# A change to a kernel

A Trainium2 kernel in Tile for eight cores. Each change is traced through the code before it is run; then its result is given, and at the end why.

## The inputs

From the reference program:

~~~python
kernel_name = 'mk_seq_preln_d1_jaxref_r2_aa6592'
_drawn_inputs = setup_float32
def setup_float32(seed: int=0):
    np.random.seed(seed)
    _w = jnp.asarray
    def _L0_attn_setup():
        import jax, jax.numpy as jnp
        import numpy as np
        BATCH, SEQ, D_MODEL = (4, 1024, 512)
        D_STATE, D_CONV = (16, 4)
        def _silu(u):
            return u * jax.nn.sigmoid(u)
        key = jax.random.key(0)
        ks = jax.random.split(key, 6)
        s = 0.02
        x = jax.random.normal(ks[0], (BATCH, SEQ, D_MODEL), jnp.float32)
        in_proj_w = jax.random.normal(ks[1], (2 * D_MODEL, D_MODEL), jnp.float32) * s
        conv_w = jax.random.normal(ks[2], (D_MODEL, D_CONV), jnp.float32) * s
        conv_b = jax.random.normal(ks[3], (D_MODEL,), jnp.float32) * s
        x_proj_w = jax.random.normal(ks[4], (2 * D_STATE + 1, D_MODEL), jnp.float32) * s
        A_log = jnp.log(jnp.broadcast_to(jnp.arange(1, D_STATE + 1, dtype=jnp.float32), (D_MODEL, D_STATE)))
        D_param = jnp.ones((D_MODEL,), jnp.float32)
        out_proj_w = jax.random.normal(ks[5], (D_MODEL, D_MODEL), jnp.float32) * s
        return {'x': x, 'in_proj_w': in_proj_w, 'conv_w': conv_w, 'conv_b': conv_b, 'x_proj_w': x_proj_w, 'A_log': A_log, 'D_param': D_param, 'out_proj_w': out_proj_w}
    _L0_attn_in = _L0_attn_setup()
    def _L0_ffn_setup():
        import jax, jax.numpy as jnp
        import numpy as np
        TOP_K = 2
        EPS = 1e-10
        key = jax.random.key(0)
        k1, k2, k3, k4 = jax.random.split(key, 4)
        B, S, H, E = (4, 1024, 512, 8)
        tokens = jax.random.normal(k1, (B, S, H), dtype=jnp.float32)
        router_w = jax.random.normal(k2, (E, H), dtype=jnp.float32) * (1.0 / np.sqrt(H))
        router_b = jax.random.normal(k3, (E,), dtype=jnp.float32) * 0.01
        expert_weights = jax.random.normal(k4, (E, H, H), dtype=jnp.float32) * (1.0 / np.sqrt(H))
        return {'tokens': tokens, 'router_w': router_w, 'router_b': router_b, 'expert_weights': expert_weights}
    _L0_ffn_in = _L0_ffn_setup()
    _d = {'L0_attn_x': _L0_attn_in['x'], 'L0_attn_in_proj_w': _L0_attn_in['in_proj_w'], 'L0_attn_conv_w': _L0_attn_in['conv_w'], 'L0_attn_conv_b': _L0_attn_in['conv_b'], 'L0_attn_x_proj_w': _L0_attn_in['x_proj_w'], 'L0_attn_A_log': _L0_attn_in['A_log'], 'L0_attn_D_param': _L0_attn_in['D_param'], 'L0_attn_out_proj_w': _L0_attn_in['out_proj_w'], 'L0_ffn_router_w': _L0_ffn_in['router_w'], 'L0_ffn_router_b': _L0_ffn_in['router_b'], 'L0_ffn_expert_weights': _L0_ffn_in['expert_weights']}
    _x0 = _d['L0_attn_x']
    _d['L0_attn_x'] = jax.random.normal(jax.random.fold_in(jax.random.key(0), 1), (8, 1024, 512), dtype=_x0.dtype)
    del _x0
    return _d
def setup_float32(seed=0):
    import zlib
    import numpy as np
    out = dict(_drawn_inputs(seed))
    spreads = {'L0_attn_D_param': (1.0, 0.6)}
    factors = {'L0_attn_in_proj_w': 2.886,
     'L0_attn_conv_w': 3.533,
     'L0_attn_conv_b': 3.38,
     'L0_attn_x_proj_w': 8.0,
     'L0_attn_A_log': 8.0,
     'L0_attn_out_proj_w': 2.727}
    for name, (base, spread) in spreads.items():
        noise = np.random.default_rng([zlib.crc32(name.encode()), seed]).standard_normal(out[name].shape)
        drawn = base * np.exp(spread * noise) if base else spread * noise
        out[name] = jnp.asarray(drawn.astype(out[name].dtype))
    for name, factor in factors.items():
        out[name] = (out[name] * factor).astype(out[name].dtype)
    return out
def setup_inputs():
    return {k: jnp.asarray(v).astype(jnp.bfloat16) for k, v in setup_float32(0).items()}
~~~

## The kernel

This version passes the check below.

~~~python
from contextlib import ExitStack
from concourse import mybir, bass
import concourse.tile as tile
from concourse.libnrt import PhysicalAddress, logical_to_physical_core_id, get_dma_mask_from_physical
BF = mybir.dt.bfloat16
F32 = mybir.dt.float32
U32 = mybir.dt.uint32
ALU = mybir.AluOpType
AF = mybir.ActivationFunctionType
ET = mybir.EngineType
L, D, NS, NE, DT = 1024, 512, 16, 8, 4
CHUNKS = [384, 384, 256]
PIECES = [3, 3, 1, 1]
LA, LAG, NDBD, NH, STAG = 9, 8, 32, 6, 12
LM = max(CHUNKS)
LN_EPS = 1e-5
EPS = 1e-10
def input_shard_spec():
    return {"L0_attn_x": (("core_a", "core_b", "hbm"), None, None)}
def route(arm, r_src, r_dst):
    base = arm.logical - arm.logical % 8
    s = logical_to_physical_core_id(base + r_src, arm.node_id_4)
    d = logical_to_physical_core_id(base + r_dst, arm.node_id_4)
    pa = PhysicalAddress.from_phys(d, node_id=arm.node_id_4)
    return pa, get_dma_mask_from_physical(s, d)
class Streams:
    def __init__(self):
        self.items = []
    def add(self, gen, delay=1):
        self.items.append([gen, delay])
    def tick(self):
        for it in list(self.items):
            it[1] -= 1
            if it[1] <= 0:
                try:
                    it[1] = next(it[0]) or 1
                except StopIteration:
                    self.items.remove(it)
    def drain(self, n=2000):
        while self.items:
            self.tick()
            n -= 1
            assert n, "streams stuck"
class Banks:
    def __init__(self, pool):
        self.pool, self.tags, self.live = pool, ["mm"], 0
    def free(self):
        return self.live < 2 * len(self.tags)
    def take(self, shape, dtype=F32):
        self.live += 1
        tag = self.tags[0]
        self.tags = self.tags[1:] + [tag]
        return self.pool.tile(shape, dtype, name=tag, tag=tag, bufs=2)
    def drop(self):
        self.live -= 1
def kernel(tc, ins, outs):
    nc = tc.nc
    V, A, P, T, S = nc.vector, nc.scalar, nc.gpsimd, nc.tensor, nc.sync
    x_in = ins["L0_attn_x"]
    out = outs[0]
    NCH = len(CHUNKS)
    NL = L // 128
    starts = [sum(CHUNKS[:i]) for i in range(NCH)]
    with (
        tc.sbuf_pool(name="const", bufs=1) as cp,
        tc.sbuf_pool(name="work", bufs=1) as wp,
        tc.psum_pool(name="psum", bufs=1) as pp,
        tc.tile_pool(name="dram", bufs=1, space=bass.MemoryType.DRAM) as dp,
    ):
        def w_tile(shape, dtype, name, bufs):
            return wp.tile(shape, dtype, name=name, tag=name, bufs=bufs)
        resp = [cp.tile([128, n, D], BF, name=f"x{i}") for i, n in enumerate(PIECES)]
        xt = res = [resp[i][:, j] for i, n in enumerate(PIECES) for j in range(n)]
        win = cp.tile([128, DT, 2 * D], BF, name="win")
        cw = cp.tile([128, DT, 4], BF, name="cw")
        cb = cp.tile([128, DT], BF, name="cb")
        alog = cp.tile([128, DT, NS], BF, name="alog")
        dpar = cp.tile([128, DT], BF, name="dpar")
        wxr = cp.tile([33, D], BF, name="wxr")
        wo = cp.tile([128, DT, D], BF, name="wo")
        rwr = cp.tile([NE, D], BF, name="rwr")
        rb = cp.tile([1, NE], BF, name="rb")
        wexp = cp.tile([128, NE, DT, D], BF, name="wexp")
        ident = cp.tile([128, 128], BF, name="ident")
        identf = cp.tile([128, 128], F32, name="identf")
        ones = cp.tile([128, 128], BF, name="ones")
        epst = cp.tile([128, 1], F32, name="epst")
        iota = cp.tile([128, 2, NE], F32, name="iota")
        carry = cp.tile([128, DT, NS], BF, name="carry")
        cbf = cp.tile([128, DT], F32, name="cbf")
        nega = cp.tile([128, DT, NS], F32, name="nega")
        cdiag = cp.tile([128, DT, 4, 128], BF, name="cdiag")
        ddiag = cp.tile([128, DT, 128], BF, name="ddiag")
        wx = cp.tile([128, DT, 33], BF, name="wx")
        rw = cp.tile([128, DT, NE], BF, name="rw")
        mhi = cp.tile([128, DT, NE], BF, name="mhi")
        mlo = cp.tile([128, DT, NE], BF, name="mlo")
        srep = cp.tile([128, NE], F32, name="srep")
        rbrep = cp.tile([128, NE], F32, name="rbrep")
        xrh = cp.tile([128, NL, NE], BF, name="xrh")
        xrl = cp.tile([128, NL, NE], BF, name="xrl")
        xs = cp.tile([128, DT, 4 + LM], BF, name="xs")
        banks = Banks(pp)
        bg = Streams()
        st = [dict() for _ in CHUNKS]
        live = {}
        x2live, kpos, moeq = [0], [0], [0]
        def load_x(t):
            S.dma_start(out=xt[t], in_=x_in[0, t * 128:(t + 1) * 128, :])
        def early_loads():
            for t in range(CHUNKS[0] // 128):
                load_x(t)
            S.dma_start_transpose(win[:, :, 0:D], ins["L0_attn_in_proj_w"][0:D, :])
            S.dma_start(out=wxr[:], in_=ins["L0_attn_x_proj_w"][:, :])
            S.dma_start(out=cw[:], in_=ins["L0_attn_conv_w"].rearrange("(t p) k -> p t k", p=128))
            with nc.allow_non_contiguous_dma(reason="small per-channel vectors"):
                S.dma_start(out=cb[:], in_=ins["L0_attn_conv_b"].rearrange("(t p) -> p t", p=128))
                S.dma_start(out=dpar[:], in_=ins["L0_attn_D_param"].rearrange("(t p) -> p t", p=128))
            S.dma_start(out=alog[:], in_=ins["L0_attn_A_log"].rearrange("(t p) n -> p t n", p=128))
            S.dma_start_transpose(win[:, :, D:2 * D], ins["L0_attn_in_proj_w"][D:2 * D, :])
            for t in range(CHUNKS[0] // 128, NL):
                load_x(t)
        lt = {}
        def late_loads():
            S.dma_start_transpose(wo[:], ins["L0_attn_out_proj_w"][:, :])
            lt["won"] = w_tile([128, DT, D], BF, "xe", 3)
            S.dma_start(out=lt["won"][:], in_=ins["L0_attn_out_proj_w"].rearrange("(t p) d -> p t d", p=128))
            S.dma_start(out=rwr[:], in_=ins["L0_ffn_router_w"][:, :])
            S.dma_start(out=rb[:], in_=ins["L0_ffn_router_b"].rearrange("(o e) -> o e", o=1))
            for h in range(2):
                lt["xT", h] = w_tile([128, DT, L // 2], BF, "xe", 3)
                S.dma_start_transpose(lt["xT", h][:], x_in[0, h * (L // 2):(h + 1) * (L // 2), :])
            for e in range(NE):
                S.dma_start(out=wexp[:, e], in_=ins["L0_ffn_expert_weights"][e].rearrange("(t p) d -> p t d", p=128))
        def early_consts():
            A.preload_act_table_set("natural_log_exp_and_others")
            P.memset(ident[:], 0.0)
            P.affine_select(out=ident[:], in_=ident[:], compare_op=ALU.not_equal, fill=1.0, base=0,
                            pattern=[[-1, 128]], channel_multiplier=1)
            P.memset(epst[:], LN_EPS)
            P.memset(ones[:], 1.0)
            P.memset(xs[:, :, 0:4], 0.0)
            for e in range(NE):
                P.memset(iota[:, :, e:e + 1], float(e))
            P.tensor_copy(identf[:], ident[:])
        def diag_consts():
            for dt in range(DT):
                P.affine_select(out=cdiag[:, dt], in_=cw[:, dt].unsqueeze(2).to_broadcast([128, 4, 128]),
                                compare_op=ALU.is_equal, fill=0.0, base=0, pattern=[[0, 4], [-1, 128]], channel_multiplier=1)
            P.affine_select(out=ddiag[:], in_=dpar[:].unsqueeze(2).to_broadcast([128, DT, 128]),
                            compare_op=ALU.is_equal, fill=0.0, base=0, pattern=[[0, DT], [-1, 128]], channel_multiplier=1)
        spare = []
        def spin(n):
            for _ in range(0 if x2live[0] > CHUNKS[-1] // 128 else n):
                T.matmul(spare[-1], ident[:], ident[:], start=True, stop=True)
        def need_bank():
            while not banks.free():
                yield 1
        def setup_router():
            yield from need_bank()
            ps = banks.take([128, DT, NE], BF)
            for dt in range(DT):
                T.transpose(ps[:, dt], rwr[:, dt * 128:(dt + 1) * 128], ident[0:NE, 0:NE])
            yield 1
            A.copy(rw[:], ps[:])
            banks.drop()
            yield 2
            yield from need_bank()
            ps = banks.take([128, DT + 2, NE])
            for dt in range(DT):
                for ot in range(DT):
                    T.matmul(ps[:, dt], lt["won"][:, ot, dt * 128:(dt + 1) * 128], rw[:, ot], start=ot == 0, stop=ot == DT - 1)
            for dt in range(DT):
                T.matmul(ps[:, DT], ones[:], rw[:, dt], start=dt == 0, stop=dt == DT - 1)
            T.matmul(ps[:, DT + 1], ones[0:1, :], rb[:], start=True, stop=True)
            yield 2
            A.copy(mhi[:], ps[:, 0:DT])
            A.copy(srep[:], ps[:, DT])
            A.copy(rbrep[:], ps[:, DT + 1])
            yield 1
            V.tensor_tensor(mlo[:], ps[:, 0:DT], mhi[:], ALU.subtract)
            banks.drop()
            yield 1
            yield from need_bank()
            ps = banks.take([128, NL, NE])
            for t in range(NL):
                h, o = divmod(t, NL // 2)
                for dt in range(DT):
                    T.matmul(ps[:, t], lt["xT", h][:, dt, o * 128:(o + 1) * 128], rw[:, dt], start=dt == 0, stop=dt == DT - 1)
                if t % 2:
                    yield 1
            yield 1
            A.copy(xrh[:], ps[:])
            yield 2
            V.tensor_tensor(xrl[:], ps[:], xrh[:], ALU.subtract)
            banks.drop()
        def head(c):
            first = c == 0
            Lc, l0 = CHUNKS[c], starts[c]
            NT = Lc // 128
            s = st[c]
            mv = w_tile([128, NT, 2], F32, "mv", 2)
            r = w_tile([128, NT], F32, "rstd", 2)
            for t in range(NT):
                bs = w_tile([128, 6], F32, "bs", 4)
                V.bn_stats(bs[:], xt[l0 // 128 + t])
                V.bn_aggr(mv[:, t], bs[:])
                yield 1
            yield 1
            while live.get("hold"):
                yield 1
            A.activation(r[:], mv[:, :, 1], AF.Ln, bias=epst[:])
            A.activation(r[:], r[:], AF.Exp, scale=-0.5)
            if first:
                A.preload_act_table_set("silu_and_others")
            yield 1
            xnT = w_tile([128, DT, Lc], BF, "xnT", 1)
            tps, xns = {}, {}
            for t in range(NT + 2):
                if t < NT:
                    xns[t] = w_tile([128, D], BF, "xn", 3)
                    V.tensor_scalar(xns[t][:], xt[l0 // 128 + t], mv[:, t, 0:1], r[:, t:t + 1], ALU.subtract, ALU.mult)
                if 1 <= t <= NT:
                    yield from need_bank()
                    if first:
                        spin(8)
                    tps[t - 1] = banks.take([128, DT, 128], BF)
                    for dt in range(DT):
                        T.transpose(tps[t - 1][:, dt], xns[t - 1][:, dt * 128:(dt + 1) * 128], ident[:])
                if t >= 2:
                    (V.tensor_copy if first and t % 2 else A.copy)(xnT[:, :, (t - 2) * 128:(t - 1) * 128], tps[t - 2][:])
                    banks.drop()
                yield 1
            if first:
                V.tensor_copy(cbf[:], cb[:])
                ps = banks.take([128, DT, 64], BF)
                for dt in range(DT):
                    T.transpose(ps[:, dt, 0:33], wxr[:, dt * 128:(dt + 1) * 128], ident[0:33, 0:33])
                V.tensor_copy(wx[:], ps[:, :, 0:33])
                banks.drop()
            else:
                Lp = CHUNKS[c - 1]
                V.tensor_copy(xs[:, :, 0:4], xs[:, :, Lp:Lp + 4])
            pend = None
            def evac():
                et, ps = pend
                (V.tensor_copy if first and et % 2 else A.copy)(xs[:, et, 4:4 + Lc], ps[:])
                banks.drop()
            def proj(off):
                yield from need_bank()
                ps = banks.take([128, Lc])
                for dt in range(DT):
                    T.matmul(ps[:], win[:, dt, off:off + 128], xnT[:, dt], start=dt == 0, stop=dt == DT - 1)
                    if dt == 1 and not first:
                        yield 1
                return ps
            for et in range(DT):
                ps = yield from proj(et * 128)
                if pend:
                    evac()
                pend = (et, ps)
                yield 1
            evac()
            yield 1
            xc = s["xc"] = w_tile([128, DT, Lc], BF, "xc", 3)
            zs = s["zs"] = w_tile([128, DT, Lc], BF, "zs", 3)
            def conv(et):
                yield from need_bank()
                ps = banks.take([128, Lc])
                for k in range(4):
                    T.matmul(ps[:], cdiag[:, et, k], xs[:, et, 1 + k:1 + k + Lc], start=k == 0, stop=k == 3)
                A.activation(xc[:, et], ps[:], AF.Silu, bias=cbf[:, et:et + 1])
                banks.drop()
            def zproj(et):
                yield from need_bank()
                ps = banks.take([128, Lc])
                for dt in range(DT):
                    T.matmul(ps[:], win[:, dt, D + et * 128:D + (et + 1) * 128], xnT[:, dt], start=dt == 0, stop=dt == DT - 1)
                A.activation(zs[:, et], ps[:], AF.Silu)
                banks.drop()
            def silus(fs):
                while live.get("hold"):
                    yield 1
                live["hold"] = True
                A.preload_act_table_set("silu_and_others")
                for f in fs:
                    for et in range(DT):
                        yield from f(et)
                        yield 1
                A.preload_act_table_set("natural_log_exp_and_others")
                live["hold"] = False
            if first:
                for et in range(DT):
                    yield from conv(et)
                A.preload_act_table_set("natural_log_exp_and_others")
                s["zgate"] = lambda: silus([zproj])
            else:
                yield from silus([conv, zproj])
            yield 1
            yield from need_bank()
            pr = banks.take([128, NT, 33])
            for t in range(NT):
                for dt in range(DT):
                    T.matmul(pr[:, t], xc[:, dt, t * 128:(t + 1) * 128], wx[:, dt], start=dt == 0, stop=dt == DT - 1)
            yield 1
            sq, sa = w_tile([128, NT, 1], F32, "sq", 2), w_tile([128, NT, 1], F32, "sa", 2)
            A.activation(sa[:], pr[:, :, 32:33], AF.Abs)
            A.activation(sa[:], sa[:], AF.Exp, scale=-1.0)
            A.activation(sa[:], sa[:], AF.Ln, bias=1.0)
            yield 2
            yield from need_bank()
            pc = banks.take([NS, Lc])
            for dt in range(DT):
                T.matmul(pc[:], wx[:, dt, NS:2 * NS], xc[:, dt], start=dt == 0, stop=dt == DT - 1)
            yield 1
            V.scalar_tensor_tensor(sq[:], pr[:, :, 32:33], 0.0, sa[:], ALU.max, ALU.add)
            dB = s["dB"] = w_tile([128, NS, NT], BF, "dB", 3)
            V.tensor_tensor(dB[:].rearrange("p n t -> p t n"), pr[:, :, 0:NS], sq[:].to_broadcast([128, NT, NS]), ALU.mult)
            banks.drop()
            ct = w_tile([NS, Lc], BF, "ct", 1)
            A.copy(ct[:], pc[:])
            banks.drop()
            cd = dp.tile([NS, Lc], BF, name=f"cd{c}")
            S.dma_start(out=cd[:], in_=ct[:])
            s["cd"], s["crep"] = cd, []
            bg.add(dbd_stream(c))
            bg.add(crep_stream(c))
            if first:
                bg.tick()
            yield 1
            yield from need_bank()
            dr = banks.take([128, Lc])
            for t in range(NT):
                T.matmul(dr[:, t * 128:(t + 1) * 128], sq[:, t].to_broadcast([128, 128]), identf[:], start=True, stop=True)
            xcT = s["xcT"] = w_tile([128, NT, D], BF, "xcT", 3)
            s["yg"] = w_tile([128, DT, Lc], BF, "yg", 2)
            def xtr(t):
                ps = banks.take([128, DT, 128], BF)
                for dt in range(DT):
                    T.transpose(ps[:, dt], xc[:, dt, t * 128:(t + 1) * 128], ident[:])
                return ps
            def xcp(t, ps):
                (V.tensor_copy if first else A.copy)(xcT[:, t], ps[:].rearrange("p a b -> p (a b)"))
                banks.drop()
            if first:
                A.activation(nega[:], alog[:], AF.Exp)
                V.tensor_scalar(nega[:], nega[:], -1.0, None, ALU.mult)
            yield 1
            o = 0 if first else 1
            dl = s["dl"] = w_tile([128, o + Lc], F32, "dl", 3)
            if o:
                A.mul(dl[:, 0:1], epst[:], 0.0)
            A.copy(dl[:, o:o + Lc], dr[:])
            banks.drop()
            yield 1
            for t in range(NT):
                yield from need_bank()
                ps = xtr(t)
                yield 1
                xcp(t, ps)
            s["ready"] = True
        def crep_stream(c):
            s = st[c]
            for n in range(0, NS, 2):
                while c and live.get("crepfree", 0) <= (c - 1) * 8 + n // 2 - 2:
                    yield 1
                cr = w_tile([128, 2, CHUNKS[c]], BF, "crep", 10)
                for j in range(2):
                    S.dma_start(out=cr[:, j], in_=s["cd"][n + j:n + j + 1, :].to_broadcast([128, CHUNKS[c]]))
                s["crep"].append(cr)
                if c:
                    yield 1
            if c == 0:
                late_loads()
        def dbd_stream(c):
            s = st[c]
            s["dbd"] = {}
            NT = CHUNKS[c] // 128
            for n in range(NS):
                while c * NS + n - NDBD >= live.get("dbdfree", 0):
                    yield 1
                db = w_tile([128, NT, 128], BF, "dbd", NDBD)
                P.affine_select(out=db[:], in_=s["dB"][:, n, :].unsqueeze(2).to_broadcast([128, NT, 128]),
                                compare_op=ALU.is_equal, fill=0.0, base=0,
                                pattern=[[0, NT], [-1, 128]], channel_multiplier=1)
                s["dbd"][n] = db
                if n >= 5 or c:
                    left = 64 * c - kpos[0] - 6
                    yield max(1, min(4, left // (NS - n))) if c else 1
        KEYS = [(c, dt, n) for c in range(NCH) for dt in range(DT) for n in range(NS)]
        NK = len(KEYS)
        def bgen(k):
            if k >= NK:
                return
            c, dt, n = KEYS[k]
            s, Lc = st[c], CHUNKS[c]
            while n not in s["dbd"]:
                bg.tick()
            b = live["b", k] = pp.tile([128, 512], F32, name="b", tag="b", bufs=2)
            o = 1 if c else 0
            if c:
                T.matmul(b[:, 0:1], ident[:], carry[:, dt, n:n + 1], start=True, stop=True)
            for t in range(Lc // 128):
                T.matmul(b[:, o + t * 128:o + (t + 1) * 128], s["xcT"][:, t, dt * 128:(dt + 1) * 128], s["dbd"][n][:, t], start=True, stop=True)
            if c == 0 and not banks.live:
                spare[0] = b[:, 384:512]
                spin(1)
            if dt == DT - 1:
                live["dbdfree"] = c * NS + n + 1
        daq = []
        def da_flush():
            for _ in range(2):
                if daq and not live.get("hold"):
                    da(daq.pop(0))
        def da(k):
            if k >= NK:
                return
            c, dt, n = KEYS[k]
            W = CHUNKS[c] + (c > 0)
            dA = live["dA", k] = w_tile([128, W], F32, "dA", LA + 2)
            A.activation(dA[:], st[c]["dl"][:, 0:W], AF.Exp, scale=nega[:, dt, n:n + 1])
        def scan(k):
            c, dt, n = KEYS[k]
            Lc = CHUNKS[c]
            if n % 2 == 0:
                live["h", k // 2] = live["hs", k // 2] = w_tile([128, 2, Lc + (c > 0)], BF, "h", NH)
            h = live["h", k // 2]
            W = Lc + (c > 0)
            V.tensor_tensor_scan(h[:, n % 2], live.pop(("dA", k))[:], live.pop(("b", k))[:, 0:W], 0.0, ALU.mult, ALU.add)
        def save(k):
            c, dt, n = KEYS[k]
            if n % 2 and c < NCH - 1:
                A.copy(carry[:, dt, n - 1:n + 1], live["hs", k // 2][:, :, CHUNKS[c] - (c == 0)])
            live.pop(("hs", k // 2), None)
        def hmul(k):
            c, dt, n = KEYS[k]
            hc = live["hc", k // 2] = w_tile([128, 2, CHUNKS[c]], BF, "hc", NH)
            E = V if k == NK - 1 else P
            E.tensor_tensor(hc[:], live.pop(("h", k // 2))[:, :, (c > 0):], st[c]["crep"][n // 2][:], ALU.mult)
            if dt == DT - 1:
                live["crepfree"] = c * 8 + n // 2 + 1
        def ysum(k):
            if not 0 <= k < NK:
                return
            c, dt, n = KEYS[k]
            if n == 0:
                live["y", c, dt] = pp.tile([128, CHUNKS[c]], F32, name="y", tag="y", bufs=2)
                T.matmul(live["y", c, dt][:], ddiag[:, dt], st[c]["xc"][:, dt], start=True, stop=False)
            y = live["y", c, dt]
            T.matmul(y[:], ident[:], live["hc", k // 2][:, n % 2], start=False, stop=n == NS - 1)
            if n == NS - 1:
                live["gate"] = (c, dt)
        def gate():
            if "gate" in live:
                c, dt = live.pop("gate")
                V.tensor_tensor(st[c]["yg"][:, dt], live.pop(("y", c, dt))[:], st[c]["zs"][:, dt], ALU.mult)
                if dt == DT - 1:
                    bg.add(post(c), 2)
        def chain(c, t, tail):
            s = st[c]
            gt = starts[c] // 128 + t
            ts = slice(t * 128, (t + 1) * 128)
            sm = lambda n, name, d=F32: w_tile([128, n], d, name, 3)
            while x2live[0] >= 2 and not tail:
                yield 1
            x2live[0] += 1
            xtag = "y" if tail else "x2"
            x2 = pp.tile([128, D], F32, name=xtag, tag=xtag, bufs=2)
            T.matmul(x2[:], ident[:], xt[gt], start=True, stop=False)
            for dt in range(DT):
                T.matmul(x2[:], s["yg"][:, dt, ts], wo[:, dt], start=False, stop=dt == DT - 1)
            yield 1
            yield from need_bank()
            lg = banks.take([128, NE])
            T.matmul(lg[:], ident[:], xrh[:, gt], start=True, stop=False)
            T.matmul(lg[:], ident[:], xrl[:, gt], start=False, stop=False)
            for dt in range(DT):
                T.matmul(lg[:], s["yg"][:, dt, ts], mhi[:, dt], start=False, stop=False)
                T.matmul(lg[:], s["yg"][:, dt, ts], mlo[:, dt], start=False, stop=dt == DT - 1)
            if tail:
                spin(16)
            yield 2
            bs, mv = w_tile([128, 6], F32, "bs2", 3), sm(2, "mv2")
            V.bn_stats(bs[:], x2[:])
            V.bn_aggr(mv[:], bs[:])
            yield 1
            while live.get("hold"):
                yield 1
            r, nmr, lt1, lgs = sm(1, "r2"), sm(1, "nmr"), sm(NE, "lt1"), sm(NE, "lgs")
            A.activation(r[:], mv[:, 1:2], AF.Ln, bias=epst[:])
            V.scalar_tensor_tensor(lt1[:], srep[:], mv[:, 0:1], lg[:], ALU.mult, ALU.subtract, reverse1=True)
            banks.drop()
            A.activation(r[:], r[:], AF.Exp, scale=-0.5)
            yield 1
            V.scalar_tensor_tensor(nmr[:], mv[:, 0:1], -1.0, r[:], ALU.mult, ALU.mult)
            V.scalar_tensor_tensor(lgs[:], lt1[:], r[:], rbrep[:], ALU.mult, ALU.add)
            yield 1
            xn = w_tile([128, D], BF, "xn2", 2)
            A.activation(xn[:], x2[:], AF.Identity, bias=nmr[:], scale=r[:])
            m8, ix, negm = sm(8, "m8"), sm(8, "ix", U32), sm(1, "negm")
            V.max(m8[:], lgs[:])
            if tail:
                spin(12)
            yield 1
            A.mul(negm[:], m8[:, 0:1], -1.0)
            V.max_index(ix[:], m8[:], lgs[:])
            yield from need_bank()
            tp = banks.take([128, DT, 128], BF)
            for ht in range(DT):
                T.transpose(tp[:, ht], xn[:, ht * 128:(ht + 1) * 128], ident[:])
            while live.get("hold"):
                yield 1
            ex, sz, e2 = sm(NE, "ex"), sm(2, "sz"), sm(2, "e2")
            A.activation(ex[:], lgs[:], AF.Exp, bias=negm[:], accum_out=sz[:, 1:2])
            A.activation(e2[:], m8[:, 0:2], AF.Exp, bias=negm[:], accum_out=sz[:, 0:1])
            mk = w_tile([128, 2, NE], F32, "mk", 3)
            yield 1
            V.tensor_tensor(mk[:], iota[:], ix[:, 0:2].unsqueeze(2).to_broadcast([128, 2, NE]), ALU.is_equal)
            xnT = w_tile([128, DT, 128], BF, "xn2T", 2)
            A.copy(xnT[:], tp[:])
            banks.drop()
            yield 1
            s_, Z = sz[:, 0:1], sz[:, 1:2]
            dm, g, cc, cf = sm(2, "dm"), sm(1, "g"), sm(2, "cc2"), sm(NE, "cf", BF)
            V.scalar_tensor_tensor(dm[:, 0:1], Z, EPS, s_, ALU.mult, ALU.add)
            V.scalar_tensor_tensor(dm[:, 1:2], dm[:, 0:1], EPS, s_, ALU.mult, ALU.max)
            yield 1
            V.reciprocal(dm[:], dm[:])
            if tail:
                spin(12)
            V.tensor_scalar(g[:], dm[:, 0:1], s_, EPS, ALU.mult, ALU.mult)
            V.tensor_scalar(cc[:], e2[:], dm[:, 1:2], None, ALU.mult)
            yield 1
            V.scalar_tensor_tensor(cc[:], cc[:], g[:], cc[:], ALU.mult, ALU.add)
            V.tensor_tensor(mk[:], mk[:], cc[:].unsqueeze(2).to_broadcast([128, 2, NE]), ALU.mult)
            yield 1
            V.tensor_tensor(cf[:], mk[:, 0], mk[:, 1], ALU.add)
            yield 1
            cr = w_tile([128, NE, 128], BF, "cr", 2)
            def crmm(hf):
                ps = banks.take([128, 4, 128])
                for j in range(4):
                    e = hf * 4 + j
                    T.matmul(ps[:, j], cf[:, e:e + 1].to_broadcast([128, 128]), ident[:], start=True, stop=True)
                return ps
            xes = []
            bg.add(moe(c, t, x2, xes, tail), 1)
            for hf in range(2):
                yield from need_bank()
                ps = crmm(hf)
                yield 1
                A.copy(cr[:, hf * 4:(hf + 1) * 4], ps[:])
                banks.drop()
                yield 1
                xe = w_tile([128, 4, DT, 128], BF, "xe", 3)
                V.tensor_tensor(xe[:], xnT[:].unsqueeze(1).to_broadcast([128, 4, DT, 128]),
                                cr[:, hf * 4:(hf + 1) * 4].unsqueeze(2).to_broadcast([128, 4, DT, 128]), ALU.mult)
                xes.append(xe)
        def moe(c, t, x2, xes, tail):
            gt = starts[c] // 128 + t
            step = 4 if tail else 2
            while moeq[0] != gt:
                yield 1
            for i0 in range(0, NE * DT, step):
                while i0 // (4 * DT) >= len(xes):
                    yield 1
                for i in range(i0, i0 + step):
                    e, ht = divmod(i, DT)
                    T.matmul(x2[:], xes[e // 4][:, e % 4, ht], wexp[:, e, ht], start=False,
                             stop=i == NE * DT - 1, skip_group_check=True)
                yield 1
            moeq[0] += 1
            yield 1
            A.copy(res[gt], x2[:])
            x2live[0] -= 1
            i = next(i for i in range(len(PIECES)) if pstart[i] + PIECES[i] > gt)
            if gt == pstart[i] + PIECES[i] - 1:
                gather(i)
        def post(c):
            tail = c == NCH - 1
            if tail:
                spare.append(pp.tile([128, 128], F32, name="b", tag="b", bufs=2)[:])
            for t in range(CHUNKS[c] // 128):
                bg.add(chain(c, t, tail), 1 + t * (3 if tail else STAG))
            yield 1
        pstart = [sum(PIECES[:i]) for i in range(len(PIECES))]
        recv = [dp.tile([7, 128, n, D], BF, name=f"recv{i}") for i, n in enumerate(PIECES)]
        link = []
        def gather(i):
            cc = link[0]
            rows = slice(pstart[i] * 128, (pstart[i] + PIECES[i]) * 128)
            for arm in tc.SwitchCoreId([ET.Pool, ET.SP], n=128):
                rank = arm.logical % 8
                if rank:
                    pa, mask = route(arm, rank, 0)
                    cc.remote_dma(recv[i][rank - 1], resp[i][:], remote_sem=cc.sems[i],
                                  pid=pa.pnc, routing_id=pa.rid, dma_engine_mask=mask)
                else:
                    if i == 0:
                        cc.wait_entry_barrier(synchronizes=[])
                    S.dma_start(out=out[0, rows, :].rearrange("(t p) f -> p t f", p=128), in_=resp[i][:])
                    n = sum(bin(route(arm, r, 0)[1]).count("1") for r in range(1, 8))
                    cc.wait_inc(cc.sems[i], n, acquire=[recv[i][:]])
                    for r in range(7):
                        S.dma_start(out=out[r + 1, rows, :].rearrange("(t p) f -> p t f", p=128), in_=recv[i][r])
        with tc.manual_schedule(engines={ET.Activation, ET.DVE, ET.PE, ET.Pool, ET.SP}), ExitStack() as stack:
            early_loads()
            early_consts()
            spare.append(pp.tile([128, 128], F32, name="b", tag="b", bufs=2)[:])
            spin(44)
            diag_consts()
            banks.tags = ["mm", "x2", "y"]
            for _ in head(0):
                pass
            while banks.tags[0] != "mm":
                banks.tags = banks.tags[1:] + banks.tags[:1]
            banks.tags = ["mm"]
            def zg():
                yield from st[0]["zgate"]()
                s0done.append(1)
            s0done = []
            def heads():
                while not s0done:
                    yield 1
                for c in range(1, NCH):
                    while c > 2 and KEYS[min(kpos[0], NK - 1)][0] < c - 2:
                        yield 1
                    yield from head(c)
            bg.add(zg(), 12)
            bg.add(setup_router(), 16)
            bg.add(heads(), 15)
            bgen(0)
            for k in range(LA):
                da(k)
            for k in range(NK + LAG + 1):
                if k < NK:
                    c, dt, n = KEYS[k]
                    kpos[0] = k
                    if k == 48:
                        link.append(stack.enter_context(tc.collective(
                            replica_groups=[list(range(8))], shared_outs=[t[:] for t in recv], sems=len(PIECES))))
                    if k + LA < NK:
                        cl = KEYS[k + LA][0]
                        while not st[cl].get("ready"):
                            bg.tick()
                    bgen(k + 1)
                    daq.append(k + LA)
                    da_flush()
                    while ("dA", k) not in live:
                        bg.tick()
                        da_flush()
                    scan(k)
                    if k % 2 == 0 and k:
                        save(k - 1)
                    if n % 2 == 1:
                        hmul(k)
                ysum(k - LAG)
                if k % 16 != (NS - 1 + LAG) % 16 or k >= NK:
                    if k % 16 == (NS + 1 + LAG) % 16 or k >= NK:
                        gate()
                if k < NK + 2:
                    bg.tick()
            bg.drain()
~~~

## The check

Each version is built for the chip and then run in the instruction-level simulator with its race detector on. The run must end, and the outputs must be finite and agree with the reference within bounds. A version can fail by a data race, a semaphore race, a deadlock, NaN or inf, wrong values, a read of memory that it has not written, or a refusal by the build. The simulator fills memory that was never written with NaN and refuses most reads of bytes that still belong to an earlier tile. Tile gives a tile its slot at its first write; tiles of one tag take their slots in the order in which the code first writes them, while other ready work may be reordered; a deadlock over slots is found when the kernel is built.

## Change 1, to the kernel above

~~~diff
--- before.py
+++ after.py
@@ -11,7 +11,7 @@
 L, D, NS, NE, DT = 1024, 512, 16, 8, 4
 CHUNKS = [384, 384, 256]
 PIECES = [3, 3, 1, 1]
-LA, LAG, NDBD, NH, STAG = 9, 8, 32, 6, 12
+LA, LAG, NDBD, NH, STAG = 12, 8, 28, 6, 12
 LM = max(CHUNKS)
 LN_EPS = 1e-5
 EPS = 1e-10
@@ -104,6 +104,7 @@
         bg = Streams()
         st = [dict() for _ in CHUNKS]
         live = {}
+        daq = []
         x2live, kpos, moeq = [0], [0], [0]
         def load_x(t):
             S.dma_start(out=xt[t], in_=x_in[0, t * 128:(t + 1) * 128, :])
@@ -153,6 +154,8 @@
         def spin(n):
             for _ in range(0 if x2live[0] > CHUNKS[-1] // 128 else n):
                 T.matmul(spare[-1], ident[:], ident[:], start=True, stop=True)
+        def lag(n):
+            yield n + min(4, (len(daq) + 1) // 2)
         def need_bank():
             while not banks.free():
                 yield 1
@@ -213,7 +216,7 @@
             A.activation(r[:], r[:], AF.Exp, scale=-0.5)
             if first:
                 A.preload_act_table_set("silu_and_others")
-            yield 1
+            yield from lag(1)
             xnT = w_tile([128, DT, Lc], BF, "xnT", 1)
             tps, xns = {}, {}
             for t in range(NT + 2):
@@ -286,7 +289,7 @@
                 for f in fs:
                     for et in range(DT):
                         yield from f(et)
-                        yield 1
+                        yield 1 + et % 2
                 A.preload_act_table_set("natural_log_exp_and_others")
                 live["hold"] = False
             if first:
@@ -307,7 +310,7 @@
             A.activation(sa[:], pr[:, :, 32:33], AF.Abs)
             A.activation(sa[:], sa[:], AF.Exp, scale=-1.0)
             A.activation(sa[:], sa[:], AF.Ln, bias=1.0)
-            yield 2
+            yield from lag(1)
             yield from need_bank()
             pc = banks.take([NS, Lc])
             for dt in range(DT):
@@ -362,9 +365,9 @@
         def crep_stream(c):
             s = st[c]
             for n in range(0, NS, 2):
-                while c and live.get("crepfree", 0) <= (c - 1) * 8 + n // 2 - 2:
-                    yield 1
-                cr = w_tile([128, 2, CHUNKS[c]], BF, "crep", 10)
+                while c and live.get("crepfree", 0) <= c * 8 + n // 2 - 9:
+                    yield 1
+                cr = w_tile([128, 2, CHUNKS[c]], BF, "crep", 9)
                 for j in range(2):
                     S.dma_start(out=cr[:, j], in_=s["cd"][n + j:n + j + 1, :].to_broadcast([128, CHUNKS[c]]))
                 s["crep"].append(cr)
@@ -407,7 +410,6 @@
                 spin(1)
             if dt == DT - 1:
                 live["dbdfree"] = c * NS + n + 1
-        daq = []
         def da_flush():
             for _ in range(2):
                 if daq and not live.get("hold"):
@@ -491,7 +493,7 @@
             V.scalar_tensor_tensor(lt1[:], srep[:], mv[:, 0:1], lg[:], ALU.mult, ALU.subtract, reverse1=True)
             banks.drop()
             A.activation(r[:], r[:], AF.Exp, scale=-0.5)
-            yield 1
+            yield from lag(1)
             V.scalar_tensor_tensor(nmr[:], mv[:, 0:1], -1.0, r[:], ALU.mult, ALU.mult)
             V.scalar_tensor_tensor(lgs[:], lt1[:], r[:], rbrep[:], ALU.mult, ALU.add)
             yield 1
@@ -501,7 +503,7 @@
             V.max(m8[:], lgs[:])
             if tail:
                 spin(12)
-            yield 1
+            yield from lag(1)
             A.mul(negm[:], m8[:, 0:1], -1.0)
             V.max_index(ix[:], m8[:], lgs[:])
             yield from need_bank()
@@ -513,6 +515,7 @@
             ex, sz, e2 = sm(NE, "ex"), sm(2, "sz"), sm(2, "e2")
             A.activation(ex[:], lgs[:], AF.Exp, bias=negm[:], accum_out=sz[:, 1:2])
             A.activation(e2[:], m8[:, 0:2], AF.Exp, bias=negm[:], accum_out=sz[:, 0:1])
+            yield from lag(1)
             mk = w_tile([128, 2, NE], F32, "mk", 3)
             yield 1
             V.tensor_tensor(mk[:], iota[:], ix[:, 0:2].unsqueeze(2).to_broadcast([128, 2, NE]), ALU.is_equal)
@@ -551,7 +554,10 @@
                 yield 1
                 A.copy(cr[:, hf * 4:(hf + 1) * 4], ps[:])
                 banks.drop()
-                yield 1
+                yield from lag(1)
+                while live.get("xe", 0) >= 3:
+                    yield 1
+                live["xe"] = live.get("xe", 0) + 1
                 xe = w_tile([128, 4, DT, 128], BF, "xe", 3)
                 V.tensor_tensor(xe[:], xnT[:].unsqueeze(1).to_broadcast([128, 4, DT, 128]),
                                 cr[:, hf * 4:(hf + 1) * 4].unsqueeze(2).to_broadcast([128, 4, DT, 128]), ALU.mult)
@@ -568,6 +574,8 @@
                     e, ht = divmod(i, DT)
                     T.matmul(x2[:], xes[e // 4][:, e % 4, ht], wexp[:, e, ht], start=False,
                              stop=i == NE * DT - 1, skip_group_check=True)
+                if (i0 + step) % (4 * DT) == 0:
+                    live["xe"] -= 1
                 yield 1
             moeq[0] += 1
             yield 1
~~~

### Trace

**Step 1, the diff in order.**
- Constants: LA 9→12 makes tag "dA" 14 deep instead of 11. NDBD 32→28 sets tag "dbd" and its wait.
- `daq` moves up, before the first generator that can read it. New `lag(n)` yields n + min(4, (len+1)//2).
- head: the yield after `rstd` and the yield after `sa` become `lag(1)`. silus yields 1 + et % 2.
- crep_stream: new wait bound, tag "crep" 10→9. The old `daq = []` is removed.
- chain: four waits become or gain `lag(1)`, and a gate on `live["xe"]` precedes each "xe" tile. moe decrements it every 16 matmuls.

**Step 2, names.** `daq` is one list and never rebound, so `lag` and `da_flush` see the same object. `live["xe"]` is set by the chain before moe can find `xes` non-empty. `i0 + step` hits 16 and 32 for step 2 and for step 4, so there are two decrements per chain, matching two tiles.

**Step 3, space.** Bytes per partition, padded to 32. Const: 8192 (x) + 8192 (win) + 32768 (wexp) + 4096 (wo) + 4096 (cdiag) + 3104 (xs) + 5664 (others) = 66112. Work: xe 12288, head smalls 256+128+288+768, xnT 3072, xn 3072, xc 9216, zs 9216, xcT 9216, yg 6144, dl 4704, crep 9×1536 = 13824, dbd 28×768 = 21504, dA 14×1568 = 21952, h 9408, hc 9216, chain smalls 1728, xn2 2048, xn2T 2048, cr 4096; sum 144192. Total 210304, which is 96 more than before. The Trainium skill's SBUF page gives about 208 KiB usable. It fits by about 2,500.

**Step 4, dA slots.** At k the newest tile is at most k+12, and scan(k-1) has been emitted. Tiles k..k+12 are 13, against 14 slots. The backlog flush of two never passes k+12, because entries are appended one per k.

**Step 5, dbd.** Tile m = 16c+n reuses the slot of m-28. `while c * NS + n - NDBD >= dbdfree` passes only when dbdfree ≥ m-27, so tile m-28 has had its dt 3 reader emitted. c=1, n=12 needs dbdfree 1, set by bgen(48). c=2, n=15 needs 20, set by bgen(115), well before bgen(143). No spin in bgen can wait on a future k.

**Step 6, crep.** Tile m = 8c+n/2 reuses m-9 and passes when crepfree ≥ m-8, exactly the index of the freed tile plus one. m=9 needs hmul(49); m=15 needs hmul(61), while its first use is hmul(79). m=17 needs hmul(113), used at 131; m=23 needs hmul(125), used at 143. The list index exists in time.

**Step 7, can `hold` and two banks lock?** A chain waits on `hold` while owning a bank ("lg" or "tp"), and silus needs a bank while holding. Two such chains would stop everything. The ticks must be counted.
- zg: hold from tick 12 to 18. The router owns one bank at 16–17, 19–22 and 23–30. Heads start at 18.
- head(1): `rstd` at 22, daq 2, so the loop begins at 24; it waits for the router's bank from 26 to 30. Projections run 33–41, hold 42–54.
- k=52 finds chunk 1 not ready and ticks on the spot. `pr` at 55, `lag` 5 from 56, `pc` at 61, ready at 68. From here tick = k+17.
- head(2): `rstd` at 71 with daq 7, resume at 76, projections 80–88, hold 89–101 (k 72–84). dA 84 was made at k=72, so scan(84) is fed; k=85 flushes 85 and 86.
- gate (0,3) fires at k=73. The three chains are timed for ticks 92, 104 and 116.

Chain 0 takes `lg` at 93 and stops at `hold` at 96 with one bank. Chain 1 starts only at 104, after the hold ended. The second bank stays with silus, whose conv and zproj take and drop within one turn. No later head exists, so the lock is not reached.

**Step 8, bank contention after 101.** `pr` is owned from 102 and `pc` wanted at 108; chain 1 owns `lg` until 108. The head gets `pc` at 109. Chunk 2 is ready near tick 115, k=98, before it is demanded at k=116. An `lg` or `tp` owner needs no second bank before its drop.

**Step 9, xe order.** Could a later chain fill the three slots before the moe in turn has both tiles? Unequal lags shrink the gap. Chain 0: lag 5 at 101, 4 at 107, 2 at 111; xe at 121 and 123. Chain 1: lag 4 at 108, 1 at 113, xe at 123 and wanted at 125. Chain 0 precedes it in the list, so the order is A0, A1, B0. B1 is refused with the counter at 3 until moe 0 lowers it at 128, and passes at 129. Chain 2 waits on `x2live` until about 138. The gate is met with no bank owned, since `banks.drop()` precedes it.

For chunk 1 daq is 0, so the stagger is kept, with x2live admitting two. In the tail the chains are 3 ticks apart and xe0 to xe1 takes 2: D0, D1, E0, then E1 once moe releases D0. No inversion.

**Step 10, first xe against the preloads.** "won" and both "xT" fill the three slots without counting. Their readers are all emitted in setup_router, done by tick 30; the first xe is at 121.

**Step 11, remaining tags.** "xn2", "xn2T" and "cr" are two deep with two chains admitted. A third chain starts only after `x2live[0] -= 1`, behind all reads of the first. The "yg" slot of chunk 0 is reused at k near 153; its last chain reads it by tick 138.

**Step 12, weighing.** Added yields alter the emission order. Each slot reuse found has its old readers emitted earlier, so in-order queues cannot circle. The riskiest new access is chain 1's xe beside a lagging chain 0, closed by chain 0's place in the list and by `while live.get("xe", 0) >= 3`. The residual danger is the hold and bank lock should a tick count above be off; about eight ticks separate chain 1's first bank request from it. The forecast is a pass.

Verdict before the run: it passes the check (chance of passing: 86 in 100).

### Result

The version passed the check.

## Why change 1 passed

A near version deadlocked:

~~~text
concourse.bass_interp.DeadlockException: Deadlock detected!
Tile crep_2430 (needed by I-2431, InstDMACopy from kernel.py::372) is waiting for a slot of tag 'crep' (without tag= or offset=, a tile's tag is its name) of pool 'work' (bufs=9); all of that tag's slots are held by crep_1286, crep_1294, crep_1304, crep_1364, crep_1399, crep_1435, crep_1471, crep_1516, crep_2070.
Tile xe_2357 (needed by I-2358, InstTensorTensor from kernel.py::559) is waiting for a slot of tag 'xe' (without tag= or offset=, a tile's tag is its name) of pool 'work' (bufs=3); all of that tag's slots are held by xe_2275, xe_2319, xe_2321.
[cut]
~~~

From that version to this one:

~~~diff
--- before.py
+++ after.py
@@ -556,4 +556,7 @@
                 banks.drop()
                 yield from lag(1)
+                while live.get("xe", 0) >= 3:
+                    yield 1
+                live["xe"] = live.get("xe", 0) + 1
                 xe = w_tile([128, 4, DT, 128], BF, "xe", 3)
                 V.tensor_tensor(xe[:], xnT[:].unsqueeze(1).to_broadcast([128, 4, DT, 128]),
@@ -572,4 +575,6 @@
                     T.matmul(x2[:], xes[e // 4][:, e % 4, ht], wexp[:, e, ht], start=False,
                              stop=i == NE * DT - 1, skip_group_check=True)
+                if (i0 + step) % (4 * DT) == 0:
+                    live["xe"] -= 1
                 yield 1
             moeq[0] += 1
~~~

The weakest place is the tag "xe", with three slots. `lag` and the longer `hold` delay chain 0 of chunk 0 more than chain 1, so a start gap of 12 ticks shrinks to 2. By recount the tiles are due at ticks 121 (A0), 123 (A1), 123 (B0) and 125 (B1). `moe` emits two matmuls a tick, so A0's last reader comes at 128.

Without the gate, B1's multiply enters the DVE queue at 125 and waits for A0's slot. Later scans sit behind it, and PE work waiting for those scans sits in front of A0's remaining matmuls: a circle. The near version's message fits: xe_2357 waits while xe_2275 and the close pair xe_2319, xe_2321 hold the slots, likely B1 against A0, A1 and B0. The crep_2430 wait is likely a consequence, since the differing lines touch only "xe".

Here `while live.get("xe", 0) >= 3` keeps B1 unwritten until `live["xe"] -= 1` follows A0's sixteenth matmul, so B1 is emitted at 129. The deciding rule, from the check's text, is that a tile takes its slot at first write; under in-order queues that write is safe when the old tile's readers are already emitted. `banks.drop()` comes before the gate, so waiting there keeps no bank.

On a chip. No chip run of this version is shown, and a pass in the simulator leaves that open.

The trace in hindsight. The forecast was right, and step 9 decided it: its order A0, A1, B0, then B1 held until 129, recounts exactly, and the order of the four tiles fits the near version's message. Three statements are false. Step 12 says "about eight ticks separate chain 1's first bank request from it": hold ends at 101 and chain 1 takes `lg` at 105, four ticks. Step 11 says "its last chain reads it by tick 138": `x2live` drops at 138, so chain 2 reads "yg" at 139 and 140, still far before k=153, tick 170. Step 11 also says that a third chain starts only after `x2live[0] -= 1`, but `while x2live[0] >= 2 and not tail` exempts the tail: by recount its second chain starts at tick 216 while chunk 1's last chain lowers `x2live` only at 223. That is harmless, since chunk 1's last reads of "xn2", "xn2T" and "cr" are emitted by 208 and the tail's second chain first writes "xn2" at 222. The space total, 210304 bytes, recounts. The pass settles the hold-and-bank doubt and the space doubt for this build.

To carry over. When a change adds uneven delays to generators sharing a small tag under a manual schedule, recount each tile's first write against the tick at which the reused slot's last reader is emitted, and look for a gate counted on that reader.
